# A change to a kernel

A Trainium2 kernel in raw Bass. Each change is traced through the code before it is run; then its result is given, and at the end why.

## The inputs

From the reference program:

~~~python
kernel_name = 'mk_prb_d2_jaxref_r8_0c3c84'
~~~

The reference program's inputs, by name, type and shape:

~~~text
L0_attn_x: float32 [8, 512, 128]
L0_attn_Q: float32 [64, 128, 16]
L0_attn_K: float32 [64, 128, 16]
L0_attn_V: float32 [64, 128, 16]
L0_attn_W: float32 [128, 64, 16]
L0_ffn_router_weight: float32 [32, 128]
L0_ffn_e_score_bias: float32 [32]
L0_ffn_gate_up_proj: float32 [32, 128, 128]
L0_ffn_down_proj: float32 [32, 128, 64]
L0_ffn_shared_gate_w: float32 [128, 128]
L0_ffn_shared_up_w: float32 [128, 128]
L0_ffn_shared_down_w: float32 [128, 128]
L1_attn_norm_w: float32 [128]
L1_attn_Wq: float32 [128, 128]
L1_attn_Wk: float32 [128, 64]
L1_attn_Wv: float32 [128, 64]
L1_attn_Wo: float32 [128, 128]
L1_attn_gate: float32 []
L1_attn_log_temperature: float32 []
L1_ffn_qweights: int32 [6, 128, 128]
L1_ffn_scales: float32 [6, 128, 8]
L1_ffn_biases: float32 [6, 128]
L1_ffn_lora_a: float32 [6, 32, 128]
L1_ffn_lora_b: float32 [6, 128, 32]
L1_ffn_ln_gamma: float32 [3, 128]
L1_ffn_ln_beta: float32 [3, 128]
~~~

## The kernel

This version passes the check below. Parts that the changes do not touch are left out, as marked.

~~~python
from contextlib import ExitStack
import concourse.bass as bass
from concourse import mybir
F32 = mybir.dt.float32
F32R = mybir.dt.float32r
BF16 = mybir.dt.bfloat16
I32 = mybir.dt.int32
U32 = mybir.dt.uint32
ACT = mybir.ActivationFunctionType
ALU = mybir.AluOpType
AX = mybir.AxisListType.X
P = 128
B, T, D = 8, 512, 128
TILES = T // P
H0, DQ = 16, 64
PAIRS = H0 // 2
E, I, TOPK = 32, 64, 6
UNITS = 1 + E // 2
# ... lines 19 to 24 stand in the diff
EPS_L2 = 1e-12
NORM_MIN = 1e-12
NEG = -1e30
GONE = -3e38
TAKEN = 3e38
SCALE0 = (DQ / D) / DQ
OUT0 = 1.0 / H0
G = 4
ROUNDS0 = B * PAIRS
# ... lines 34 to 41 left out
VHALVES = H0 * DQ // 512
FILLS = TILES * VHALVES
# ... lines 44 to 47 left out
HALF = 1280
# ... lines 49 to 55 left out
        self.eng, self.sem, self.base, self.n = eng, sem, base, 0
    def step(self, ins):
        ins.then_inc(self.sem, 1)
        self.n += 1
        self.eng.wait_ge(self.sem, self.base + self.n)
        return self
def build(nc, a, out_dram):
    with ExitStack() as ctx:
        def sb(name, shape, dt=F32):
            return ctx.enter_context(nc.sbuf_tensor(name, shape, dt))
        def sem(name):
            return ctx.enter_context(nc.semaphore(name))
        x_all = sb("x_all", [P, B, TILES, D])
        v_all = sb("v_all", [P, TILES, H0 * DQ])
        with ExitStack() as first:
            wqkv_hi = first.enter_context(nc.sbuf_tensor("wqkv_hi", [P, 3, PAIRS, P], F32R))
            with ExitStack() as raw:
                wqkv_raw = raw.enter_context(nc.sbuf_tensor("wqkv_raw", [P, 3, PAIRS, P], F32))
# ... lines 74 to 79 stand in the diff
        down_hi = sb("down_hi", [P, UNITS, D], F32R)
        w_out0 = sb("w_out0", [P, PAIRS, D])
        with ExitStack() as raw:
# ... lines 83 to 85 left out
        ebias = sb("ebias", [P, E])
        wqkv1 = sb("wqkv1", [P, QKV1])
        norm_w = sb("norm_w", [P, 1])
# ... lines 89 to 95 stand in the diff
        ln_g = sb("ln_g", [P, BLOCKS])
        ln_b = sb("ln_b", [P, BLOCKS])
        ident = sb("ident", [P, P])
# ... lines 99 to 114 left out
            hm_third = units.enter_context(nc.sbuf_tensor("hm_third", [P, 2, T], F32R))
        probs = sb("probs", [P, 2 * HALF])
        xn = probs[:, 2 * T:3 * T].rearrange("p (t d) -> p t d", d=D)
        sg_third = probs[:, 3 * T:4 * T]
# ... lines 119 to 133 left out
        spread = crow[:, 0, :].rearrange("p (t d) -> p t d", d=D)
# ... lines 135 to 141 left out
        with ExitStack() as first:
            gu_hi = first.enter_context(nc.sbuf_tensor("gu_hi", [P, UNITS, 2 * P], F32R))
            with ExitStack() as raw:
                gu_raw = raw.enter_context(nc.sbuf_tensor("gu_raw", [P, UNITS, 2 * P], F32))
            gu_lo = first.enter_context(nc.sbuf_tensor("gu_lo", [P, UNITS, 2 * P], F32R))
        room0 = sb("room0", [P, UNITS * 2 * P])
        room1 = sb("room1", [P, UNITS * 2 * P])
        mv_b = mv[:, :, :].rearrange("p (b t) s -> p b t s", t=TILES)
        rstd_b = rstd[:, :].rearrange("p (b t) -> p b t", t=TILES)
        flat_pt = pt[:, :, :, :, :].rearrange("p h j t q -> p (h j t q)")
        flat_yt = yt[:, :, :].rearrange("p n t -> p (n t)")
        flat_crow = crow[:, :, :].rearrange("p n t -> p (n t)")
        flat_rrow = rrow[:, :, :].rearrange("p n t -> p (n t)")
        qw = flat_crow[:, 0:NLIN * D].rearrange("p (n d) -> p n d", n=NLIN).bitcast(I32)
# ... lines 156 to 163 stand in the diff
        xn1 = [rows(room[g][:, 0:T]) for g in range(G)]
        ht = [room[g][:, T:2 * T] for g in range(G)]
        gt = [room[g][:, 2 * T:3 * T] for g in range(G)]
# ... lines 167 to 172 left out
        psum = ctx.enter_context(nc.psum_tensor("psum", [P, 8, 512], F32))
        bank = [psum[:, i, :] for i in range(8)]
# ... lines 175 to 209 left out
        def copied1(n):
            return ROUNDS0 + n - n // G
# ... lines 212 to 216 left out
        lora_loaded = sem("lora_loaded")
# ... lines 218 to 226 left out
        rw_hi_ready = sem("rw_hi_ready")
        rw_lo_ready = sem("rw_lo_ready")
        gu_hi_ready = sem("gu_hi_ready")
# ... lines 230 to 236 stand in the diff
        rstd_ready = sem("rstd_ready")
        row_ready = sem("row_ready")
        tr_done = sem("tr_done")
# ... lines 240 to 253 left out
        v_done = sem("v_done")
        v_taken = sem("v_taken")
# ... lines 256 to 271 left out
        rinv0_copied = sem("rinv0_copied")
        rinv0_stored = sem("rinv0_stored")
        rrow0_loaded = [sem(f"rrow0_loaded{i}") for i in range(RROWS)]
        y_divided = sem("y_divided")
        y_done = sem("y_done")
        y_ready = sem("y_ready")
# ... lines 278 to 280 left out
        hm_ready = sem("hm_ready")
# ... lines 282 to 286 left out
        down_done = sem("down_done")
# ... lines 288 to 325 left out
        def turned_rows1(k):
            return pt1 if k % 2 else pt
# ... lines 328 to 335 left out
        def low_wait(eng, n):
            b, u = n // UNITS, n % UNITS
            if u in POOL_LO:
# ... lines 339 to 345 stand in the diff
        WQKV_PIECES = [(slice(0, 2), slice(0, 1)), (slice(2, 3), slice(0, PAIRS)), (slice(0, 2), slice(1, 2)), (slice(0, 2), slice(2, PAIRS))]
        late_loads = [
            (down_raw[:, :, :], a["down"]), (w_out0[:, :, :], a["w_out0"]),
            (wqkv1[:, :], a["wqkv1"]), (norm_w[:, :], a["norm_w"]), (wo1[:, :], a["wo1"]),
            (gate1[:, :], a["gate1"].partition_broadcast(P)), (temp1[:, 0:1], a["temp1"].partition_broadcast(P)),
# ... lines 351 to 357 stand in the diff
        @block.sync
        def _(sp):
            def load_x(b):
                sp.dma_start(x_all[:, b, :, :], x_v[b, :, :, :]).then_inc(x_loaded[b], 16)
            wqkv_v = a["wqkv"].rearrange("p (a b n) -> p a b n", a=3, n=P)
            load_x(0)
            for i, (ab, pairs) in enumerate(WQKV_PIECES):
                sp.dma_start(wqkv_raw[:, ab, pairs, :], wqkv_v[:, ab, pairs, :]).then_inc(wqkv_loaded[i], 16)
                if i == 1:
                    sp.dma_start(rw_raw, a["router"]).then_inc(router_loaded, 16)
            sp.dma_start(ebias[:, :], a["ebias"].partition_broadcast(P)).then_inc(ebias_loaded, 16)
            sp.dma_start(gu_raw[:, :, :], a["gu"]).then_inc(gu_loaded, 16)
            for dst, src in late_loads:
                sp.dma_start(dst, src).then_inc(w_loaded, 16)
            for b in range(1, B):
                load_x(b)
            def store_weights(b):
                sp.wait_ge(combt_ready, b + 1)
                sp.dma_start(weights[b, :, :].rearrange("e (t q) -> (e t) q", q=P), combt).then_inc(combt_stored, 16)
                sp.wait_ge(combt_stored, 16 * (b + 1))
            def spread_weights(b, u):
                m = b * (UNITS - 1) + u - 1
                if m >= CROWS:
                    sp.wait_ge(hm_ready, m - CROWS + 1)
                for h in range(2):
                    sp.dma_start(crow[h * I:(h + 1) * I, m % CROWS, :],
                                 weights[b, 2 * (u - 1) + h, :].partition_broadcast(I)).then_inc(crow_loaded[m % CROWS], 16)
            def store_sums(b):
                sp.wait_ge(rinv0_copied, b + 1)
                sp.dma_start(sums[b, :, :, :].rearrange("p h (t q) -> (p h t) q", q=P), rinv0_rows).then_inc(rinv0_stored, 16)
            def spread_sums0(b, p):
                n = b * PAIRS + p
                if n >= RROWS:
                    sp.wait_ge(y_divided, n - RROWS + 1)
                for h in range(2):
                    sp.dma_start(rrow[h * DQ:(h + 1) * DQ, n % RROWS, :], sums[b, p, h, :].partition_broadcast(DQ)).then_inc(rrow0_loaded[n % RROWS], 16)
            for b in range(B):
# ... lines 395 to 399 left out
                sp.wait_ge(rinv0_stored, 16 * (b + 1))
                for u in range(2, UNITS):
                    if u + CROWS < UNITS:
# ... lines 403 to 419 stand in the diff
            for half in range(2):
                t = slice(*LAST_TILES[half])
                sp.wait_ge(rows_ready, B + half)
                sp.dma_start(out_v[B - 1, :, t, :], x_all[:, B - 1, t, :]).then_inc(stored, 16)
            sp.wait_ge(stored, 16 * (B + 1))
        @block.gpsimd
        def _(pool):
            setup = Chain(pool, pool_setup, 0)
            pool.memset(mhalf[:, :], -0.5).then_inc(pool_setup, 1)
            setup.n += 1
            setup.step(pool.memset(ident[:, :], 0.0))
            pool.affine_select(out=ident[:, :], in_=ident[:, :], compare_op=ALU.not_equal, fill=1.0, base=0,
                               pattern=[[-1, P]], channel_multiplier=1).then_inc(ident_ready, 1)
            def inv_sqrt0(b):
                s = slice(b * TILES, (b + 1) * TILES)
                pool.wait_ge(var_ready, b + 2)
                pool.tensor_tensor(rstd[:, s], var[:, s], mhalf[:, s], ALU.pow).then_inc(rstd_ready, 1)
            def causal_pieces(later, hide, k):
                for h in range(P // k):
                    rows_h = slice(h * k, (h + 1) * k)
                    setup.step(pool.affine_select(out=later[rows_h, :, :], in_=later[rows_h, :, :], compare_op=ALU.is_ge, fill=1.0,
                                                  base=0, pattern=[[-k, P // k], [1, P]], channel_multiplier=-1))
                    setup.step(pool.affine_select(out=hide[rows_h, :], in_=hide[rows_h, :], compare_op=ALU.not_equal, fill=NEG,
                                                  base=0, pattern=[[-1, k]], channel_multiplier=1))
            setup.step(pool.memset(later0[:, :, :], 0.0))
            setup.step(pool.memset(hide0[:, :], 0.0))
# ... lines 446 to 451 left out
            def spread_sums1(n):
                pool.wait_ge(rinv_ready, ROUNDS0 + 2 * n + 2)
# ... lines 454 to 458 left out
            def divide_pair(b, p):
                n = b * PAIRS + p
                pool.wait_ge(rrow0_loaded[n % RROWS], 32 * (n // RROWS + 1))
                pool.wait_ge(y_ready, n + 1)
                pool.tensor_tensor(yt[:, p, :], yt[:, p, :], rrow[:, n % RROWS, :], ALU.mult).then_inc(y_divided, 1)
            def low_part(b, u):
                pool.wait_ge(hi_ready, b * UNITS + u + 1)
# ... lines 466 to 479 left out
            def second_layer_ones():
                setup.step(pool.memset(bias_on[:, :], 0.0))
                for part in range(3):
                    setup.step(pool.memset(bias_on[32 * part:32 * part + 1, :], 1.0))
            def bias_part(part):
                pool.wait_ge(w1_loaded, W1_LOADS)
                rest = slice(32 * part, 32 * part + 32) if part else slice(0, P)
                for k in range(part):
                    if k:
                        setup.step(pool.tensor_copy(bias_bf[rest, :, :], bias_raw[rest, :, :]))
                    setup.step(pool.tensor_tensor(bias_raw[rest, :, :], bias_raw[rest, :, :], bias_bf[rest, :, :], ALU.subtract))
                setup.step(pool.tensor_copy(bias_bf[rest, :, :], bias_raw[rest, :, :]))
            def second_layer_weights():
                for part in range(3):
# ... lines 494 to 502 stand in the diff
                setup.step(pool.tensor_tensor(rstd[:, s], var[:, s], mhalf[:, s], ALU.pow))
                pool.tensor_tensor(nmr[:, s], nmean[:, s], rstd[:, s], ALU.mult)
                setup.step(pool.tensor_tensor(rsmall[:, 1, s], rstd[:, s], rstd[:, s], ALU.mult))
                setup.step(pool.tensor_tensor(rsmall[:, 1, s], rsmall[:, 1, s], mv[:, s, 1], ALU.mult))
                setup.step(pool.tensor_scalar(rsmall[:, 1, s], rsmall[:, 1, s], EPS_RMS, None, ALU.add))
                pool.tensor_tensor(rsmall[:, 0, s], rsmall[:, 1, s], mhalf[:, s], ALU.pow).then_inc(x1_rstd_ready, 1)
# ... lines 509 to 517 left out
            for k in range(len(DOWN_PIECES)):
                split_down(k)
            for b in range(B):
# ... lines 521 to 530 stand in the diff
                    s = slice((n0 + g) * TILES, (n0 + g + 1) * TILES)
                    pool.wait_ge(var1_ready, (q * BLOCKS + k) * G + g + 1)
                    setup.step(pool.tensor_tensor(rstd[:, s], var[:, s], mhalf[:, s], ALU.pow))
                    pool.tensor_tensor(nmr[:, s], nmean[:, s], rstd[:, s], ALU.mult).then_inc(nmr_ready, 1)
                def add_rows1(g):
                    pool.wait_ge(tr1_done[g], q + 1)
                    pool.tensor_tensor(xn1[g], xn1[g], x_all[:, n0 + g, :, :], ALU.add).then_inc(xr_ready[g], 1)
                def inv_norms(g, half):
                    c = slice(half * TILES // 2 * (H1 + KV1), (half + 1) * TILES // 2 * (H1 + KV1))
                    pool.wait_ge(ss1_ready, n0 + g + 1)
                    pool.tensor_tensor(rn1[:, g, c], ss1[:, g, c], mhalf[:, 0:TILES // 2 * (H1 + KV1)], ALU.pow).then_inc(rn1_ready, 1)
                def norm_qk(g):
                    pool.wait_ge(rn1_ready, 2 * (n0 + g) + 2)
                    rn = rn1[:, g, :].rearrange("p (t h) -> p t h", t=TILES)
                    setup.step(pool.tensor_tensor(rn[:, :, 0:H1], rn[:, :, 0:H1], temp1[:, 1:2].unsqueeze(1).to_broadcast([P, TILES, H1]), ALU.mult))
                    qv = qkv1[g][:, :, 0:H1 * HD1].rearrange("p t (h d) -> p t h d", d=HD1)
                    kv = qkv1[g][:, :, H1 * HD1:QK].rearrange("p t (h d) -> p t h d", d=HD1)
                    pool.tensor_tensor(qv, qv, rn[:, :, 0:H1].unsqueeze(3).to_broadcast([P, TILES, H1, HD1]), ALU.mult)
                    kn_v = kn1[g].rearrange("p t (h r d) -> p t h r d", r=H1 // KV1, d=HD1)
                    for r in range(H1 // KV1):
                        last = pool.tensor_tensor(kn_v[:, :, :, r, :], kv,
                                                  rn[:, :, H1:H1 + KV1].unsqueeze(3).to_broadcast([P, TILES, KV1, HD1]), ALU.mult)
# ... lines 553 to 589 left out
                for g in range(G):
# ... lines 591 to 593 left out
                    if g < G - 1:
                        pool.wait_ge(rrow_ready, n0 + g + 1)
                        pool.wait_ge(y_ready, copied1(n0 + g + 1))
                        pool.tensor_tensor(y1t[g], y1t[g], rrow[:, 0, :], ALU.mult).then_inc(y_divided, 1)
        @block.scalar
        def _(act):
# ... lines 600 to 603 left out
            def high_wqkv(i):
                ab, pairs = WQKV_PIECES[i]
                act.wait_ge(wqkv_loaded[i], 16)
                act.activation(wqkv_hi[:, ab, pairs, :], wqkv_raw[:, ab, pairs, :], ACT.Copy).then_inc(wqkv_hi_ready, 1)
            high_wqkv(0)
            for half in range(2):
                c = slice(half * T // 2, (half + 1) * T // 2)
                act.wait_ge(tr_done, half + 1)
                act.activation(xt_hi[:, 0, c], bank[4 + half][:, 0:T // 2], ACT.Copy).then_inc(xt_hi_ready, 1)
            act.wait_ge(router_loaded, 16)
            act.activation(rw_hi, rw_raw, ACT.Copy).then_inc(rw_hi_ready, 1)
            high_wqkv(1)
            high_wqkv(2)
            def split_gu(k):
                u = GU_PIECES[k]
                act.wait_ge(gu_loaded, 16)
                act.activation(gu_hi[:, u, :], gu_raw[:, u, :], ACT.Copy).then_inc(gu_hi_ready, 1)
            def second_layer_weights():
# ... lines 622 to 630 stand in the diff
            def copy_xt(b):
                act.wait_ge(tr_done, b + 2)
                act.activation(xt_hi[:, b % 2, :], bank[4], ACT.Copy).then_inc(xt_hi_ready, 1)
            def exps(rnd, c):
                act.wait_ge(max_ready, max_count(rnd, c))
                for t in CHUNKS[c]:
                    for h in range(2):
                        w, o, s = P * (t + 1), SCORE_COL[t], slice(h * TILES + t, h * TILES + t + 1)
                        last = act.activation(probs[:, h * HALF + PROB[t]:h * HALF + PROB[t] + w], bank[score_bank(rnd, c) + h][:, o:o + w],
                                              ACT.Exp, bias=mneg[:, s], accum_out=rsum[:, rnd % 2, s])
                last.then_inc(exp_done, 1)
            def next_exps(rnd, h):
# ... lines 643 to 645 left out
                o, s = h * HALF + PROB[t], slice(h * TILES + t, h * TILES + t + 1)
                last = act.activation(probs[:, o:o + T], bank[score_bank(rnd, 0) + h], ACT.Exp, bias=mneg[:, s], accum_out=rsum[:, rnd % 2, s])
                if h:
                    last.then_inc(exp_done, 1)
            def take_values(b, fills):
                for f in fills:
                    t, half = f // VHALVES, f % VHALVES
                    act.wait_ge(v_done, b * FILLS + f + 1)
                    act.activation(v_all[:, t, half * 512:(half + 1) * 512], value_bank(b, f), ACT.Copy).then_inc(v_taken, 1)
            def round_q(n, scale):
                act.wait_ge(qk_done, n * 2 + 1)
                act.activation(qk_hi[:, n % 2, 0, :], qk_banks(n)[0], ACT.Copy, scale=scale).then_inc(qk_hi_ready, 1)
            def round_k(n):
                act.wait_ge(qk_done, n * 2 + 2)
                act.activation(qk_hi[:, n % 2, 1, :], qk_banks(n)[1], ACT.Copy).then_inc(qk_hi_ready, 1)
            def take_tile1(rnd):
                act.wait_ge(turned, turn_count(rnd, 4))
                act.activation(pt[:, :, 0:2, 1, :], turn_bank(rnd, 4).rearrange("p (h j q) -> p h j q", h=2, q=P), ACT.Copy).then_inc(pt4_ready, 1)
            def exps1(k, c, h):
# ... lines 665 to 667 left out
                if c == 0 and k >= 2:
                    act.wait_ge(rinv_ready, ROUNDS0 + k - 1)
# ... lines 670 to 674 left out
            def take_tile1_1(k):
                act.wait_ge(turned1[4], k + 1)
                act.activation(turned_rows1(k)[:, :, 0:2, 1, :], turn_bank1(k, 4).rearrange("p (h j q) -> p h j q", h=2, q=P), ACT.Copy).then_inc(pt1_ready[4], 1)
            def take_turned1(k, s):
                act.wait_ge(turned1[s], k + 1)
                act.activation(turned_rows1(k)[:, s % 2, :, 3 - s // 2, :], turn_bank1(k, s).rearrange("p (j q) -> p j q", q=P), ACT.Copy).then_inc(pt1_ready[s], 1)
            def take_sums1(n):
                act.wait_ge(sums_turned, n + 1)
                act.wait_ge(y_divided, ROUNDS0 + n)
                act.activation(rrow[:, 0, :], SUMS, ACT.Copy).then_inc(rrow_ready, 1)
            def take_sums0(b):
                act.wait_ge(rinv0_turned, b + 1)
                act.activation(rinv0_rows, SUMS[0:PAIRS * 2 * TILES, 0:P], ACT.Copy).then_inc(rinv0_copied, 1)
            def copy_y(n):
                act.wait_ge(y_done, n + 1)
                act.activation(yt[:, n % PAIRS, :], bank[6], ACT.Copy).then_inc(y_ready, 1)
            def high_part(n, u):
                if u:
                    act.wait_ge(hm_ready, n // UNITS * (UNITS - 1) + u)
# ... lines 694 to 697 left out
                act.activation(hm_hi[u % 3], sg[u % 3], ACT.Copy).then_inc(hi_ready, 1)
            def copy_acc(b):
                act.wait_ge(acc_done, b + 1)
                act.activation(acc_cols, ACC, ACT.Copy).then_inc(acc_copied, 1)
# ... lines 702 to 706 left out
            def copy_combt(b):
                act.wait_ge(combt_done, b + 1)
                act.activation(combt, WEIGHTS_BANK[:, 0:P], ACT.Copy).then_inc(combt_ready, 1)
            def first_layer(b):
                if b:
# ... lines 712 to 718 stand in the diff
                        round_q(n + 1, SCALE0)
                        round_k(n + 1)
                        exps(n, 0)
# ... lines 722 to 725 left out
                    elif b:
# ... lines 727 to 738 left out
                    if b == 0 and p >= PAIRS - len(DOWN_PIECES):
                        u = DOWN_PIECES[p - PAIRS + len(DOWN_PIECES)]
                        act.wait_ge(w_loaded, W_LOADS)
                        act.activation(down_hi[:, u, :], down_raw[:, u, :], ACT.Copy).then_inc(down_hi_ready, 1)
                    if b == 0 and p < len(GU_PIECES):
                        split_gu(p)
                    if b == 0 and p == len(GU_PIECES):
                        act.wait_ge(w_loaded, W_LOADS)
                        act.activation(w_out0[:, :, :], w_out0[:, :, :], ACT.Copy, scale=OUT0).then_inc(act_setup, 1)
                for u in range(UNITS):
                    silu(b * UNITS + u, u)
                    if u:
                        high_part(b * UNITS + u - 1, u - 1)
                    if b == B - 1:
                        if u in ROWS1_AFTER:
                            act.wait_ge(y_done, ROUNDS0)
# ... lines 755 to 760 left out
                    if b < B - 1:
                        if u == ROWS_AFTER:
                            copy_xt(b + 1)
                        if u == QK_AFTER:
                            round_q((b + 1) * PAIRS, SCALE0)
# ... lines 766 to 772 stand in the diff
                act.wait_ge(tr1_done[g], q + 1)
                act.activation(ht[g], bank[first + g], ACT.Copy).then_inc(ht_ready[g], 1)
            def norm_rows1(n0, g):
# ... lines 776 to 792 left out
            for q in range(GROUPS):
                n0 = q * G
                def take_qkv1(g):
                    act.wait_ge(qkv1_done, n0 + g + 1)
                    act.wait_ge(x1_rstd_ready, n0 + g + 1)
                    o = psum[:, 6:8, :].rearrange("p b n -> p (b n)")
# ... lines 799 to 853 left out
                def copy_y1(g):
                    act.wait_ge(y_done, ROUNDS0 + n0 + g + 1)
                    act.activation(y1t[g], bank[6], ACT.Copy).then_inc(y_ready, 1)
# ... lines 857 to 898 left out
                if q + 1 == GROUPS:
                    first, second = (slice(lo * P, hi * P) for lo, hi in LAST_TILES)
                    act.wait_ge(y_done, ROUNDS0 + B)
                    act.activation(y1t[G - 1][:, first], LAST_Y_BANKS[0][:, first], ACT.Copy).then_inc(y_ready, 1)
                    act.wait_ge(sums_turned, B)
                    act.wait_ge(y_divided, ROUNDS0 + B - 1)
                    act.activation(rrow[:, 0, second], LAST_SUMS_BANKS[1][:, second], ACT.Copy).then_inc(rrow_ready, 1)
# ... lines 906 to 910 left out
        def _(dve):
# ... lines 912 to 917 left out
            def variances0(b):
# ... lines 919 to 922 left out
                dve.tensor_scalar(var[:, s], mv[:, s, 1], EPS, None, ALU.add).then_inc(var_ready, 1)
# ... lines 924 to 946 left out
            def take_logits(b):
# ... lines 948 to 952 left out
                dve.tensor_tensor(rl[:, :, :], rl[:, :, :], lg[:, :, 0, :], ALU.add).then_inc(logits_taken, 1)
                dve.wait_ge(logits_taken, b + 1)
                chain.step(dve.tensor_reduce(sm, rl[:, :, :], AX, ALU.max, negate=True))
                dve.tensor_tensor(rl[:, :, :], rl[:, :, :], over_experts(sm), ALU.add).then_inc(rl_ready, 1)
# ... lines 957 to 981 left out
            def route_divide():
                chain.step(dve.reciprocal(ri, sm))
                dve.tensor_tensor(comb_et, comb[:, :, :], over_experts(ri), ALU.mult).then_inc(comb_ready, 1)
# ... lines 985 to 999 left out
            def rest_q(n, scale):
                dve.wait_ge(qk_hi_ready, n * 2 + 1)
                dve.scalar_tensor_tensor(qk_lo[:, n % 2, 0, :], qk_banks(n)[0], scale, qk_hi[:, n % 2, 0, :].bitcast(F32),
                                         ALU.mult, ALU.subtract).then_inc(qk_lo_ready, 1)
# ... lines 1004 to 1038 left out
            def first_variances(half):
# ... lines 1040 to 1043 left out
                dve.tensor_scalar(var[:, s], mv[:, s, 1], EPS, None, ALU.add).then_inc(var_ready, 1)
# ... lines 1045 to 1064 left out
            for f in range(4, FILLS):
                t, half = f // VHALVES, f % VHALVES
                dve.wait_ge(v_done, f + 1)
                dve.tensor_copy(v_all[:, t, half * 512:(half + 1) * 512], value_bank(0, f)).then_inc(v_taken, 1)
            def gate(n, u):
                dve.wait_ge(silu_done, n + 1)
                dve.tensor_tensor(sg[u % 3], sg[u % 3], UNIT_BANKS[u % 2][1], ALU.mult).then_inc(su_done, 1)
# ... lines 1072 to 1074 left out
            def hidden(b, u):
                m = b * (UNITS - 1) + u - 1
                dve.wait_ge(su_done, b * UNITS + u + 1)
                dve.wait_ge(crow_loaded[m % CROWS], 32 * (m // CROWS + 1))
                dve.tensor_tensor(sg[u % 3], sg[u % 3], crow[:, m % CROWS, :], ALU.mult).then_inc(hm_ready, 1)
            def add_rows(b):
# ... lines 1081 to 1086 stand in the diff
                    if p == 0 and b:
                        rest_q(n + 1, SCALE0)
                        rest_k(n + 1)
# ... lines 1090 to 1106 left out
                for u in range(UNITS):
                    if u == 0:
                        take_turned(n, [3])
                    gate(b * UNITS + u, u)
# ... lines 1111 to 1115 left out
                    if u and u - 1 not in POOL_LO:
                        low_part(b * UNITS + u - 1, u - 1)
# ... lines 1118 to 1121 left out
                        row_stats(b - 1, x_all[:, b - 1, :, :], x1_var_ready)
                    if b < B - 1:
                        if u == ROWS_AFTER:
# ... lines 1125 to 1130 stand in the diff
                for t in range(TILES):
                    last = dve.bn_stats(stats[:, b * TILES + t, :], src[:, t, :])
                chain.step(last)
# ... lines 1134 to 1136 left out
                dve.tensor_scalar(nmean[:, s], mv[:, s, 0], -1.0, None, ALU.mult)
                dve.tensor_scalar(var[:, s], mv[:, s, 1], EPS, None, ALU.add).then_inc(out_sem, 1)
            def norm_rows1(n0, g):
                dve.wait_ge(x1_rstd_ready, n0 + g + 1)
                for t in range(TILES):
                    k = (n0 + g) * TILES + t
                    last = dve.tensor_scalar(xn1[g][:, t, :], x_all[:, n0 + g, t, :], mv[:, k, 0:1], rstd[:, k:k + 1], ALU.subtract, ALU.mult)
# ... lines 1144 to 1152 left out
            for q in range(GROUPS):
# ... lines 1154 to 1160 left out
                def add_hidden(k, g):
                    dve.wait_ge(f_done, (q * (BLOCKS - 1) + k) * G + g + 1)
                    dve.scalar_tensor_tensor(ht[g], bank[g], bias_col[:, 2 * k + 1:2 * k + 2], ht[g], ALU.add, ALU.add).then_inc(h_ready, 1)
                def take_ffn(g):
# ... lines 1165 to 1167 left out
                    dve.tensor_tensor(x, x, ffn_bank(g), ALU.add).then_inc(ffn_ready, 1)
# ... lines 1169 to 1208 left out
                def add_attention(g, n0=n0):
                    dve.wait_ge(rows_done, n0 + g + 1)
                    dve.tensor_tensor(x_all[:, n0 + g, :, :].rearrange("p t d -> p (t d)"), rows1_bank(g), xn1[g].rearrange("p t d -> p (t d)"),
                                      ALU.add).then_inc(rows_ready, 1)
# ... lines 1213 to 1256 left out
                if q + 1 == GROUPS:
# ... lines 1258 to 1261 left out
                    dve.wait_ge(y_ready, copied1(B) + 1)
                    dve.tensor_tensor(y[:, cols[0]], y[:, cols[0]], LAST_SUMS_BANKS[0][:, cols[0]], ALU.mult).then_inc(y_divided, 1)
                    dve.wait_ge(y_done, ROUNDS0 + B + 1)
                    dve.wait_ge(rrow_ready, B)
                    dve.tensor_tensor(y[:, cols[1]], LAST_Y_BANKS[1][:, cols[1]], rrow[:, 0, cols[1]], ALU.mult).then_inc(y_divided, 1)
                    for half, c in enumerate(cols):
                        dve.wait_ge(rows_done, n0 + G + half)
                        dve.tensor_tensor(x[:, c], LAST_ROWS_BANKS[half][:, c], past[:, c], ALU.add).then_inc(rows_ready, 1)
# ... lines 1270 to 1277 left out
                dve.wait_ge(y_done, ROUNDS0 + n0 + G)
                dve.wait_ge(rrow_ready, n0 + G)
                dve.tensor_tensor(y1t[G - 1], bank[6], rrow[:, 0, :], ALU.mult).then_inc(y_divided, 1)
# ... lines 1281 to 1288 left out
        def _(pe):
            mm = nc.tensor.matmul
            K = dict(skip_group_check=True)
            def transpose_rows(dst, src):
                for t in range(TILES):
                    last = nc.tensor.transpose(dst[:, t * P:(t + 1) * P], src[:, t, :], ident[:, :])
                return last
            pe.wait_ge(ident_ready, 1)
            def keep_at_work(times):
                for _ in range(times):
                    mm(bank[0][:, 0:P], ident[:, :], ident[:, :], start=True, stop=True)
# ... lines 1300 to 1308 stand in the diff
                for i in which:
                    rb = qk_banks(n)[i]
                    split_matmul(nc, rb, (wqkv_hi[:, i, p, :], wqkv_lo[:, i, p, :]), (xt_hi[:, x, :], xt_lo[:, x, :]), True, True).then_inc(qk_done, 1)
            def project_values(b, fills):
                for f in fills:
                    t, half = f // VHALVES, f % VHALVES
                    if b == 0:
# ... lines 1316 to 1319 left out
                        if f in (4, 6, 7):
                            pe.wait_ge(v_taken, f - 1)
                    elif f >= 2:
                        pe.wait_ge(v_taken, b * FILLS + f - 1)
                    else:
                        pe.wait_ge(qk_lo_ready, b * PAIRS * 2 + f + 1)
                    c, n = slice(t * P, (t + 1) * P), PAIRS // VHALVES
                    w = [v[:, 2, half * n:(half + 1) * n, :].rearrange("p n m -> p (n m)") for v in (wqkv_hi, wqkv_lo)]
                    split_matmul(nc, value_bank(b, f), (xt_hi[:, b % 2, c], xt_lo[:, b % 2, c]), w, True, True).then_inc(v_done, 1)
            ROWS0 = [slice(0, DQ), slice(DQ, 2 * DQ)]
            def score_products(rnd, c, masked=False):
                hi, lo = qk_hi[:, rnd % 2, :, :], qk_lo[:, rnd % 2, :, :]
                for i, t in enumerate(CHUNKS[c]):
                    w, o = P * (t + 1), SCORE_COL[t]
                    qs_, ks = slice(t * P, (t + 1) * P), slice(0, w)
# ... lines 1335 to 1391 left out
            def weigh_values(Y, heads, m):
# ... lines 1393 to 1401 left out
                last.then_inc(y_done, 1)
# ... lines 1403 to 1416 left out
            def unit_down(b, u):
                low_wait(pe, b * UNITS + u)
# ... lines 1419 to 1425 left out
            def project_out(b, i):
                pe.wait_ge(y_divided, b * PAIRS + 2 * i + 2)
# ... lines 1428 to 1448 left out
            def router_logits(b):
                pe.wait_ge(xt_lo_ready, b + 2)
                if b:
                    pe.wait_ge(rinv0_copied, b)
# ... lines 1453 to 1466 left out
            def score_group(n):
# ... lines 1468 to 1479 left out
                if n == 0:
                    pe.wait_ge(v_taken, FILLS - 1)
# ... lines 1482 to 1492 left out
            def slot(n):
# ... lines 1494 to 1511 left out
                if p < PAIRS - 2:
                    if p:
                        pe.wait_ge(y_ready, n)
                    else:
                        pe.wait_ge(acc_copied, b) if b else pe.wait_ge(v_taken, FILLS)
# ... lines 1517 to 1519 left out
                else:
                    pe.wait_ge(y_ready, n)
# ... lines 1522 to 1527 left out
            def first_head(b):
                n = b * PAIRS
                project_out(b - 1, 0)
                unit_down(b - 1, UNITS - 3)
                project_out(b - 1, 1)
                unit_down(b - 1, UNITS - 2)
# ... lines 1534 to 1541 stand in the diff
                score_masks(n, 1, True)
                score_products(n, 0, True).then_inc(scored, 1)
                score_products(n, 1, True).then_inc(scored, 1)
                project_out(b - 1, 2)
            def units(b):
# ... lines 1547 to 1555 left out
                pe.wait_ge(y_ready, n)
                weigh_pair(n)
                turn_sums0(b)
                for u in range(2, UNITS):
                    project_unit(b, u)
                    if b < B - 1:
# ... lines 1562 to 1565 left out
                        if u == QK_AFTER:
                            pe.wait_ge(y_ready, n + 1)
                            pe.wait_ge(logits_taken, b + 2)
# ... lines 1569 to 1583 stand in the diff
            first_batch_rows()
            pe.wait_ge(xt_lo_ready, 2)
            pe.wait_ge(wqkv_lo_ready, 1)
# ... lines 1587 to 1595 left out
            pe.wait_ge(v_taken, 2)
# ... lines 1597 to 1599 left out
            pe.wait_ge(v_taken, 4)
            project_qk(1, range(2))
            project_values(0, range(4, FILLS))
# ... lines 1603 to 1623 left out
            pe.wait_ge(su_done, B * UNITS)
            pe.wait_ge(lin_ready, 1)
# ... lines 1626 to 1633 left out
            for q in range(GROUPS):
                n0 = q * G
                def turn_q(g):
                    pe.wait_ge(qkn_ready, n0 + g + 1)
                    transpose_rows(qk_banks(ROUNDS0 + n0 + g)[0], qkv1[g][:, :, 0:H1 * HD1]).then_inc(qk_done, 1)
                def turn_k(g):
                    transpose_rows(qk_banks(ROUNDS0 + n0 + g)[1], kn1[g]).then_inc(qk_done, 1)
# ... lines 1641 to 1655 left out
                def project_qkv(g):
# ... lines 1657 to 1661 left out
                    else:
                        pe.wait_ge(y_divided, ROUNDS0 + n0)
# ... lines 1664 to 1679 left out
                def lin_out(k, g):
                    pe.wait_ge(gt_ready, (q * BLOCKS + k) * G + g + 1)
                    mm(bank[g], lin[:, 2 * k + 1, :], gt[g], start=True, stop=True).then_inc(f_done, 1)
# ... lines 1683 to 1737 left out
                def output_rows(g, n0=n0):
                    pe.wait_ge(rrow_ready, n0 + g + 1)
                    pe.wait_ge(y_divided, ROUNDS0 + n0 + g + 1)
# ... lines 1741 to 1744 left out
                def last_rows(half):
                    pe.wait_ge(y_divided, ROUNDS0 + B + half)
# ... lines 1747 to 1751 left out
                def finish(k):
# ... lines 1753 to 1768 left out
                    weigh_tile(0, 2, range(3)).then_inc(y_done, 1)
# ... lines 1770 to 1776 left out
                    weigh_tile(1, 1, range(2)).then_inc(y_done, 1)
# ... lines 1778 to 1783 left out
                pe.wait_ge(qk_lo_ready, (ROUNDS0 + n0) * 2 + 2)
# ... lines 1785 to 1802 left out
                def first_pair(k):
# ... lines 1804 to 1810 left out
                    pe.wait_ge(qk_lo_ready, (ROUNDS0 + n0 + 1) * 2 + 1)
# ... lines 1812 to 1821 left out
                def even_pair(k, g):
# ... lines 1823 to 1833 left out
                    if g + 1 < G:
                        pe.wait_ge(qk_lo_ready, (ROUNDS0 + n0 + g + 1) * 2 + 1)
# ... lines 1836 to 1838 left out
                    if g + 1 < G:
                        pe.wait_ge(qk_lo_ready, (ROUNDS0 + n0 + g + 1) * 2 + 2)
# ... lines 1841 to 1849 left out
                def odd_pair(k, g):
# ... lines 1851 to 1857 left out
                    if g + 1 < G:
                        pe.wait_ge(qk_lo_ready, (ROUNDS0 + n0 + g + 1) * 2 + 2)
# ... lines 1860 to 1874 left out
                    else:
# ... lines 1876 to 1878 left out
                        pe.wait_ge(qk_lo_ready, (ROUNDS0 + n0 + 1) * 2 + 2)
# ... lines 1880 to 1884 left out
                    if g:
                        pe.wait_ge(y_ready, copied1(n0 + g - 1))
# ... lines 1887 to 1977 left out
~~~

## The check

Each version is built for the chip and then run in the instruction-level simulator with its race detector on. The run must end, and the outputs must be finite and agree with the reference within bounds. A version can fail by a data race, a semaphore race, a deadlock, NaN or inf, wrong values, a read of memory that it has not written, or a refusal by the build. The simulator fills memory that was never written with NaN and refuses most reads of bytes that still belong to an earlier tile.

## Change 1, to the kernel above

~~~diff
--- before.py
+++ after.py
@@ -19,6 +19,7 @@
 H1, KV1, HD1 = 4, 2, 32
 QKV1 = (H1 + 2 * KV1) * HD1
 R, GROUP, NLIN = 32, 16, 6
+LORA_TILES = 3
 BLOCKS = NLIN // 2
 EPS = 1e-5
 EPS_RMS = 1e-6
@@ -74,6 +75,7 @@
             wqkv_lo = first.enter_context(nc.sbuf_tensor("wqkv_lo", [P, 3, PAIRS, P], F32R))
         pt1 = sb("pt1", [P, 2, TILES, TILES, P])
         wqkv_rest = sb("wqkv_rest", [P, 2 * 3 * PAIRS * P - 2 * TILES * TILES * P])
+        lin = wqkv_rest[:, PAIRS * P:PAIRS * P + NLIN * D].rearrange("p (i o) -> p i o", o=D)
         with ExitStack() as raw:
             down_raw = raw.enter_context(nc.sbuf_tensor("down_raw", [P, UNITS, D], F32))
         down_lo = sb("down_lo", [P, UNITS, D], F32R)
@@ -89,7 +91,6 @@
         wo1 = sb("wo1", [P, D])
         gate1 = sb("gate1", [P, 1])
         temp1 = sb("temp1", [P, 2])
-        lin = sb("lin", [P, NLIN, D])
         bias_col = sb("bias_col", [P, NLIN])
         bias_bf = sb("bias_bf", [P, NLIN, D], BF16)
         bias_on = sb("bias_on", [P, P], BF16)
@@ -156,8 +157,7 @@
         qs = flat_crow[:, NLIN * D:2 * NLIN * D].rearrange("p (n d) -> p n d", n=NLIN)
         wf = flat_crow[:, 0:NLIN * D].rearrange("p (n d) -> p n d", n=NLIN)
         bias_raw = flat_rrow[:, 0:NLIN * D].rearrange("p (n d) -> p n d", n=NLIN)
-        la, lb = (flat_pt[0:R, k * NLIN * D:(k + 1) * NLIN * D].rearrange("p (n d) -> p n d", n=NLIN) for k in (0, 1))
-        lora = lin[:, :, :].rearrange("p i o -> p (i o)")
+        la, lb = (pt1[0:LORA_TILES * R, 0, 0, 2 * k:2 * k + 2, :] for k in (0, 1))
         room = [v_all[:, :, :].rearrange("p t n -> p (t n)"), room0[:, :], room1[:, :], flat_yt]
         def rows(v):
             return v.rearrange("p (t n) -> p t n", t=TILES)
@@ -230,7 +230,7 @@
         gu_lo_ready = sem("gu_lo_ready")
         act_setup = sem("act_setup")
         lora_done = sem("lora_done")
-        lora_taken = sem("lora_taken")
+        wf_ready = sem("wf_ready")
         lin_ready = sem("lin_ready")
         dve_chain = sem("dve_chain")
         var_ready = sem("var_ready")
@@ -339,7 +339,7 @@
                 eng.wait_ge(pool_lo_ready, b * len(POOL_LO) + sum(v <= u for v in POOL_LO))
             else:
                 eng.wait_ge(lo_ready, b * (UNITS - len(POOL_LO)) + u + 1 - sum(v <= u for v in POOL_LO))
-        LORA_AFTER = 16
+        LORA_AFTER, W1_AFTER = 6, 16
         WARM, WARM_BETWEEN = 9, 3
         GU_PIECES = [slice(0, 5), slice(5, 9), slice(9, 13), slice(13, UNITS)]
         DOWN_PIECES = [slice(0, 5), slice(5, 9), slice(9, 13), slice(13, UNITS)]
@@ -351,7 +351,8 @@
             (bias_col[:, :], a["bias_col"]), (ln_g[:, :], a["ln_g"]), (ln_b[:, :], a["ln_b"]),
         ]
         W_LOADS = 16 * len(late_loads)
-        lora_loads = [(la, a["la"]), (lb, a["lb"])]
+        lora_loads = [(v[r * R:(r + 1) * R, :, :], a[n].rearrange("r (j k) d -> k r j d", k=LORA_TILES)[r, :, :, :])
+                      for v, n in ((la, "la"), (lb, "lb")) for r in range(LORA_TILES)]
         w1_loads = [(qw, a["qw"]), (bias_raw, a["bias_row"].partition_broadcast(P))]
         w1_loads += [(qs[g * GROUP:(g + 1) * GROUP, :, :], a["qs"][g, :, :].partition_broadcast(GROUP)) for g in range(D // GROUP)]
         W1_LOADS = 16 * len(w1_loads)
@@ -403,17 +404,16 @@
                         spread_weights(b, u + CROWS)
                     if u in SUMS_AFTER:
                         spread_sums0(b, SUMS_AFTER.index(u))
-                    if b == 0:
-                        sp.wait_ge(y_done, PAIRS)
-                        if u == 2:
-                            for dst, src in lora_loads:
-                                sp.dma_start(dst, src).then_inc(lora_loaded, 16)
-                if b == 0:
-                    sp.wait_ge(hm_ready, UNITS - 1)
-                    sp.wait_ge(y_divided, PAIRS)
+                    if b == B - 1 and u == 2:
+                        sp.wait_ge(y_done, ROUNDS0)
+                        for dst, src in lora_loads:
+                            sp.dma_start(dst, src).then_inc(lora_loaded, 16)
+                if b == B - 2:
+                    sp.wait_ge(hm_ready, (B - 1) * (UNITS - 1))
+                    sp.wait_ge(y_divided, (B - 1) * PAIRS)
                     for dst, src in w1_loads:
                         sp.dma_start(dst, src).then_inc(w1_loaded, 16)
-                    sp.wait_ge(lin_ready, 1)
+                    sp.wait_ge(wf_ready, 1)
             for b in range(B - 1):
                 sp.wait_ge(rows_ready, b + 1)
                 sp.dma_start(out_v[b, :, :, :], x_all[:, b, :, :]).then_inc(stored, 16)
@@ -494,9 +494,8 @@
                     bias_part(part)
                 setup.step(pool.tensor_copy(wf, qw))
                 setup.step(pool.tensor_scalar(wf, wf, 1.0 / 7.5, -1.0, ALU.mult, ALU.add))
-                setup.step(pool.tensor_tensor(wf, wf, qs, ALU.mult))
-                pool.wait_ge(lora_taken, 2)
-                pool.tensor_tensor(lin[:, :, :], lin[:, :, :], wf, ALU.add).then_inc(lin_ready, 1)
+                pool.wait_ge(v_done, B * FILLS)
+                pool.tensor_tensor(lin, wf, qs, ALU.mult).then_inc(wf_ready, 1)
             def inv_sqrt1(b):
                 s = slice(b * TILES, (b + 1) * TILES)
                 pool.wait_ge(x1_var_ready, b + 1)
@@ -521,10 +520,10 @@
                 if b < B - 1:
                     inv_sqrt0(b + 1)
                 units(b)
-                if b == 0:
+                if 0 < b < B - 1:
+                    inv_sqrt1(b - 1)
+                if b == B - 2:
                     second_layer_weights()
-                elif b < B - 1:
-                    inv_sqrt1(b - 1)
             for q in range(GROUPS):
                 n0 = q * G
                 def inv_sqrt(k, g):
@@ -622,9 +621,6 @@
                 act.wait_ge(w_loaded, W_LOADS)
                 act.activation(wqkv1[:, :], wqkv1[:, :], ACT.Copy, scale=norm_w[:, 0:1])
                 act.activation(wo1[:, :], wo1[:, :], ACT.Copy, scale=gate1[:, 0:1]).then_inc(act_setup, 1)
-                act.wait_ge(lora_done, 1)
-                act.activation(lora[:, 0:512], bank[4], ACT.Copy).then_inc(lora_taken, 1)
-                act.activation(lora[:, 512:NLIN * D], bank[5][:, 0:NLIN * D - 512], ACT.Copy).then_inc(lora_taken, 1)
             def router_exps(b):
                 act.wait_ge(rl_ready, b + 1)
                 act.activation(rexp[:, :, :], rl[:, :, :], ACT.Exp).then_inc(rexp_done, 1)
@@ -712,7 +708,6 @@
                     router_exps(b)
                 if b == 1:
                     act.activation(temp1[:, 1:2], temp1[:, 0:1], ACT.Exp).then_inc(act_setup, 1)
-                    act.wait_ge(lora_taken, 2)
                 for p in range(PAIRS):
                     n = b * PAIRS + p
                     if p == 0 and b:
@@ -766,7 +761,7 @@
                             round_k((b + 1) * PAIRS)
                         if V_AFTER <= u < V_AFTER + FILLS // 2:
                             take_values(b + 1, range(2 * (u - V_AFTER), 2 * (u - V_AFTER) + 2))
-                        if b == 0 and u == LORA_AFTER:
+                        if b == 0 and u == W1_AFTER:
                             second_layer_weights()
                 high_part(b * UNITS + UNITS - 1, UNITS - 1)
             def take_ht(q, g, first=0):
@@ -1081,6 +1076,12 @@
                 dve.wait_ge(acc_turned, b + 1)
                 x = x_all[:, b, :, :].rearrange("p t d -> p (t d)")
                 dve.tensor_tensor(x, x, rows_bank(b), ALU.add).then_inc(x1_ready, 1)
+            def add_lora():
+                dve.wait_ge(wf_ready, 1)
+                dve.wait_ge(lora_done, 1)
+                tiles = lin.rearrange("p (j k) d -> p k j d", k=LORA_TILES)
+                products = psum[:, 4:4 + LORA_TILES, 0:2 * D].rearrange("p k (j d) -> p k j d", d=D)
+                dve.tensor_tensor(tiles, tiles, products, ALU.add).then_inc(lin_ready, 1)
             def first_layer(b):
                 for p in range(PAIRS):
                     n = b * PAIRS + p
@@ -1125,6 +1126,8 @@
                             split_xt(b + 1)
                         if u == LOGITS_AFTER:
                             take_logits(b + 1)
+                    elif u == LORA_AFTER:
+                        add_lora()
                 low_part(b * UNITS + UNITS - 1, UNITS - 1)
             def row_stats(b, src, out_sem):
                 s = slice(b * TILES, (b + 1) * TILES)
@@ -1300,9 +1303,12 @@
             keep_at_work(WARM)
             def add_lora():
                 pe.wait_ge(lora_loaded, 16 * len(lora_loads))
-                o = psum[:, 4:6, :].rearrange("p b n -> p (b n)")
-                for i in range(NLIN):
-                    last = mm(o[:, i * D:(i + 1) * D], la[:, i, :], lb[:, i, :], start=True, stop=True)
+                pe.wait_ge(rinv0_copied, B)
+                pe.wait_ge(y_ready, ROUNDS0)
+                for j in range(NLIN // LORA_TILES):
+                    for i in range(LORA_TILES):
+                        r = slice(i * R, (i + 1) * R)
+                        last = mm(bank[4 + i][:, j * D:(j + 1) * D], la[r, j, :], lb[r, j, :], start=True, stop=True)
                 last.then_inc(lora_done, 1)
             def project_qk(n, which):
                 x, p = n // PAIRS % 2, n % PAIRS
@@ -1534,8 +1540,6 @@
                 unit_down(b - 1, UNITS - 1)
                 pe.wait_ge(qk_lo_ready, n * 2 + 2)
                 pe.wait_ge(v_taken, (b + 1) * FILLS)
-                if b == 1:
-                    pe.wait_ge(lora_taken, 2)
                 project_qk(n + 1, range(2))
                 pe.wait_ge(su_done, b * UNITS)
                 score_masks(n, 0, True)
@@ -1569,15 +1573,12 @@
                             project_qk((b + 1) * PAIRS, range(2))
                         if V_AFTER <= u < V_AFTER + FILLS // 2:
                             project_values(b + 1, range(2 * (u - V_AFTER), 2 * (u - V_AFTER) + 2))
-                        if b == 0 and u == LORA_AFTER:
-                            pe.wait_ge(v_taken, 2 * FILLS)
-                            add_lora()
+                    elif u == LORA_AFTER:
+                        add_lora()
                     elif u in TURN1_AFTER:
                         g = TURN1_AFTER.index(u)
-                        if g == 1:
-                            pe.wait_ge(rinv0_copied, B)
-                        if g == 2:
-                            pe.wait_ge(y_ready, ROUNDS0)
+                        if g == 0:
+                            pe.wait_ge(lin_ready, 1)
                         turn_rows(0, g, 4)
                     if u >= 3:
                         unit_down(b, u - 3)
~~~

### Trace

1. Inventory, in the diff's order.
- `LORA_TILES = 3` is added.
- `lin` becomes a view of `wqkv_rest`, columns 1024 to 1791. Its own 768-column tensor goes.
- `la`, `lb` move from `flat_pt` to `pt1[0:96, 0, 0, 2k:2k+2, :]`. `lora` goes.
- Semaphore `lora_taken` goes and `wf_ready` comes.
- `LORA_AFTER` becomes 6, and `W1_AFTER = 16` is new.
- `lora_loads` becomes six DMAs.
- SP: the lora loads move to b=7, u=2. The w1 loads move to the end of b=6, followed by a wait on `wf_ready`.
- Pool: the product goes straight to `lin` after `v_done`, and the call moves to b=6.
- ACT: the two PSUM copies and one wait go.
- DVE: new `add_lora`, at b=7, u=6.
- PE: `add_lora` uses banks 4, 5, 6 at b=7, u=6. The waits of TURN1 g=1 and g=2 move into it, and g=0 waits for `lin_ready`. The b=1 wait goes.

2. What lies under `lin`? `wqkv_hi` has 3·8·128 = 3072 columns. The raw copy is freed and `wqkv_lo` takes its place, columns 3072 to 6143 of the area. After `first` closes, `pt1` takes 2·4·4·128 = 4096 columns and `wqkv_rest` takes 6144−4096 = 2048. So `wqkv_rest` begins at column 1024 of `wqkv_lo`: its 0 to 1023 are the K part and its 1024 to 2047 the V part. `lin` ends at 1792, inside the tensor and wholly on V weights.

3. When is V-lo last read? `project_values` reads `v[:, 2, ...]` and increments `v_done`, with FILLS = 4·2 = 8 per batch. The last batch's values are projected in `units(6)`, bringing it to 64. Pool runs `pool.wait_ge(v_done, B * FILLS)`, which is 64, before writing `lin`. The K part, still needed in batch 7, is not touched. That closes the overlay for the printed readers; whether an unprinted line carves `wqkv_rest` cannot be seen.

4. What lies under `la`, `lb`? Columns 0 to 511 of `pt1` are `wqkv_hi`, Q part, pairs 0 to 3. SP waits `y_done` ≥ 64. That comes from the last `weigh_pair`, which PE issues after every `project_qk`, and matmuls complete in program order per the Trainium skill's TensorE page. ACT's writes and the split's reads of these weights precede `wqkv_lo_ready`, or for pairs 2 and 3 `wqkv_rest_ready`, which PE has waited for. `pt1` is next written by second-layer copies that wait for `turned1`, later on PE than the lora matmuls. No overlap in time.

5. Shapes. `a[n].rearrange("r (j k) d -> k r j d", k=3)[r]` gives [32, 2, 128], where matrix i = 3j + k. The destination `v[r*32:(r+1)*32, :, :]` is [32, 2, 128]. Each load adds 16, six make 96, and PE waits `16 * len(lora_loads)` = 96. Every byte of partitions 0 to 95 that is read gets written.

6. The matmuls. Trips (j=0, i=0,1,2) write banks 4, 5, 6, columns 0 to 127, with operands starting at partitions 0, 32, 64. Trips with j=1 write columns 128 to 255. The Trainium skill's PSUM page forbids two row tiles in one bank at once. Row tile i writes only bank 4+i, so the rule holds. Each product is one matmul with `start=True`, so the second clearing the bank's written bits loses no data.

7. DVE mapping. `tiles` is "p (j k) d -> p k j d" and `products` is `psum[:, 4:7, 0:256]` as k, j, d. Element (k, j) of both is matrix 3j + k. The shapes are both [128, 3, 2, 128], one input is in PSUM, and the output is fp32 SBUF: legal. `norm_qk` shows the same rank in use. The value is qs·wf + lora, the same sum as before.

8. Are banks 4, 5, 6 free at b=7, u=6? The removed guards tie `turn_rows(0, g, 4)` at g=1 to `rinv0_copied` and at g=2 to `y_ready`, that is, banks 5 and 6. `add_lora` now takes both, `rinv0_copied` ≥ 8 and `y_ready` ≥ 64. Bank 4 had no guard at g=0, but that use came later than u=6 may be. Printed bank-4 users such as `copy_xt` belong to b < 7 unit loops; score turning precedes the last `weigh_pair`, so it precedes `y_ready` = 64. `rows_bank` and `turn_bank` are not printed. Nothing printed conflicts.

9. After the products, who overwrites them? The next printed writer is `turn_rows(0, 0, 4)`, now behind `pe.wait_ge(lin_ready, 1)`; g=1 and g=2 follow on PE. DVE's read is complete at that increment. This holds if the first TURN1 index exceeds 6; the list is left out.

10. Can u=6 lock up? PE needs `lora_loaded`. SP at u=2 first may run `spread_weights(7, 2+CROWS)`, waiting `hm_ready` ≥ 112+2, i.e. unit 2's hidden, which DVE reaches before u=6. Then `y_done` is already met, since `turn_sums0` precedes `store_sums`. DVE at u=6 has issued `gate` 6 and blocks on `lora_done`; PE at that point needs nothing later from DVE. ACT's `copy_y` of the last pair must come by about u=6; its line is left out.

11. The crow and rrow loan. At the end of b=6 SP waits `hm_ready` ≥ 7·16 = 112 and `y_divided` ≥ 56, so every earlier row is consumed. It loads, then waits `wf_ready` before batch 7's spreads. `wf_ready` sits on Pool's last read of `qs`, and the steps before cover `bias_raw`. Pool waits for `w1_loaded`, whose conditions come from units(6), and `v_done` = 64 comes from PE in units(6). Neither needs batch 7 from SP. No cycle.

12. Pool's order: `inv_sqrt1(b-1)` still runs for b = 1 to 6, now before the weights at b=6. `bias_bf` reaches PE through `wf_ready`, DVE, `lin_ready`, and the steps before are waited for. `lin` is written by Pool, awaited by DVE through `wf_ready`, then by PE through `lin_ready`.

13. Removed waits. `lora_taken` guarded banks 4 and 5 and the `lora` buffer in batches 0 and 1. No lora product exists there now. No printed wait on it remains. The `act_setup` count is unchanged.

14. Weighing. Every printed hazard closes. The riskiest new access is Pool's write of `lin` over the V weights, closed by `pool.wait_ge(v_done, B * FILLS)`; next is bank 4 at u=6, resting partly on unprinted bank assignments. The forecast is a pass, with the residue in unprinted indices.

Verdict before the run: it passes the check (chance of passing: 80 in 100).

### Result

The version passed the check. It also gave the right result on a Trainium2 chip.

## Why change 1 passed

A near version failed with a data race:

~~~text
RaceCondition: Single-core race (core 0)
WRITE(probs) without proper synchronization with prior op READ(hm_third) which is PE instruction #6124, but this WRITE is only synchronized with PE instructions through #6097. The current op is SDMA packets on HWDGE queue of SP (qSPDynamicHW) engines 0,1,2,3,4,5,6,7,8,9,10,11,12,13,14,15 (#399 on engine 0).
Prior Instruction I-15650 :  PE Matmult out=[dt.float32@psum_set+3584:[[4096, 128], [1, 512]]] in=[dt.float32r@hm_third_set:[[1024, 128], [1, 512]], dt.float32r@down_lo_set+256:[[2176, 128], [1, 128]]] start_tensor_calc=False stop_tensor_calc=False tile_size=(128, 128) tile_position=(0, 0)  update:S[down_done]++1
[cut]
~~~

From that version to this one:

~~~diff
--- before.py
+++ after.py
@@ -158,5 +158,5 @@
         wf = flat_crow[:, 0:NLIN * D].rearrange("p (n d) -> p n d", n=NLIN)
         bias_raw = flat_rrow[:, 0:NLIN * D].rearrange("p (n d) -> p n d", n=NLIN)
-        la, lb = (probs[0:LORA_TILES * R, k * 2 * D:(k + 1) * 2 * D].rearrange("p (j d) -> p j d", d=D) for k in (0, 1))
+        la, lb = (pt1[0:LORA_TILES * R, 0, 0, 2 * k:2 * k + 2, :] for k in (0, 1))
         room = [v_all[:, :, :].rearrange("p t n -> p (t n)"), room0[:, :], room1[:, :], flat_yt]
         def rows(v):
~~~

The easiest place to break is the home of the six lora loads. SP issues them in the last batch at `u == 2`, while the expert units still run, and their only new guard is `sp.wait_ge(y_done, ROUNDS0)`, that is 64. The bytes must therefore be ones whose old users all end by the last attention product.

This version uses `pt1[0:LORA_TILES * R, 0, 0, 2 * k:2 * k + 2, :]`, columns 0 to 511, laid over the Q part of `wqkv_hi`. Every `project_qk` precedes the last `weigh_pair` on PE, and matmuls complete in program order (the Trainium skill's TensorE page). The 64th `y_done` thus covers those reads.

The near version used columns 0 to 511 of `probs`. The message pairs that DMA write with a PE read of `hm_third`, so the two tensors share bytes. The read takes `down_lo_set+256`, unit 2 at 128 columns per unit. It is PE instruction #6124, while the write is ordered only through #6097. That is not the `y_done` increment itself: SP has already waited for `rinv0_stored`, which follows `turn_sums0`, a later PE step. The `y_done` wait frees `probs` as attention scratch but does not end the units' reads. The batch is not named; the last is likely.

`lin`, laid on V weights, is held separately by `pool.wait_ge(v_done, B * FILLS)`, also 64.

The trace in hindsight. The forecast was right. Step 4 decided it: it traced the bytes under `la` and `lb` to Q weights and closed them with `y_done` at 64. Steps 2 and 3 did the same for `lin`. Step 14 ranked the `lin` write as riskiest; the near run shows that the scratch for the lora loads was at least as exposed.

Step 1 miscounts ACT's removed waits: the diff takes out two, `act.wait_ge(lora_done, 1)` and `act.wait_ge(lora_taken, 2)`, not one. Nothing later rests on that count. Steps 3, 8, 9 and 10 rested partly on left-out lines: other carvings of `wqkv_rest`, the owners of bank 4, `TURN1_AFTER`, and the place of `copy_y`. The passing run settles these for this schedule in the simulator, with no race and no deadlock. The separate chip run gave the right result, which does not by itself prove every order.

To carry over. When a load is moved into reused scratch, list every tensor laid over those bytes, under its other names too, and check that the load's wait covers the last reader of each. A wait that ends the attention use does not end the expert units' use.
